# A change to a kernel

A Trainium2 kernel in raw Bass. Each change is traced through the code before it is run; then its result is given, and at the end why.

## The inputs

From the reference program:

~~~python
kernel_name = 'mk_sandwich_d2_jaxref_r8_98d689'
~~~

The reference program's inputs, by name, type and shape:

~~~text
L0_attn_batch: float32 [16, 512, 128]
L0_attn_W_qkv: float32 [128, 384]
L0_attn_u_qkv: float32 [384]
L0_attn_sigma_qkv: float32 [1]
L0_attn_W_proj: float32 [128, 128]
L0_attn_u_proj: float32 [128]
L0_attn_sigma_proj: float32 [1]
L0_ffn_W_gate: float32 [128, 8]
L0_ffn_W1: float32 [8, 128, 512]
L0_ffn_b1: float32 [8, 512]
L0_ffn_W2: float32 [8, 512, 128]
L0_ffn_b2: float32 [8, 128]
L1_attn_Wq: float32 [128, 128]
L1_attn_bq: float32 [128]
L1_attn_Wk: float32 [128, 128]
L1_attn_bk: float32 [128]
L1_attn_Wv: float32 [128, 128]
L1_attn_bv: float32 [128]
L1_attn_Wo: float32 [128, 128]
L1_attn_bo: float32 [128]
L1_attn_pos_emb: float32 [1, 8, 125]
L1_ffn_Win: float32 [128, 64]
L1_ffn_bin_: float32 [64]
L1_ffn_W1: float32 [64, 16]
L1_ffn_b1: float32 [64, 16]
L1_ffn_W2: float32 [64, 16]
L1_ffn_b2: float32 [64]
L1_ffn_Wout: float32 [64, 128]
L1_ffn_bout: float32 [128]
~~~

## The kernel

This version passes the check below. Parts that the changes do not touch are left out, as marked.

~~~python
import concourse.bass as bass
from concourse import mybir
from contextlib import ExitStack
F32 = mybir.dt.float32
BF16 = mybir.dt.bfloat16
ALU = mybir.AluOpType
ACT = mybir.ActivationFunctionType
AX = mybir.AxisListType
P = 128
S, N, D = 16, 512, 128
C = N // P
T = S * C
H, HD = 16, 8
SCALE = HD ** -0.5
EPS = 1e-5
E, HID = 8, 512
F = HID // P
PARTS = 6
KS = PARTS * HD
# ... lines 20 to 24 left out
LOWEST = -3.4028e38
class Ticks:
    def __init__(self, sem, base=0):
        self.sem, self.base, self.n = sem, base, 0
    def __call__(self, instruction, by=1):
# ... lines 30 to 33 left out
def await_(eng, passed, sem, value):
    eng.wait_ge(sem, value)
    eng.sem_inc(passed, 1)
def load_and_prepare(nc, a, t, sem):
# ... lines 38 to 42 left out
    def row(v, n):
        return v.rearrange("(o n) -> o n", o=1).broadcast_to([P, n])
    with ExitStack() as ctx:
# ... lines 46 to 72 left out
        attn_loads += [(pe_rep[:, :], a["L1_attn_pos_emb"][:, :, 0:NPOS + 2].broadcast_to([H, HD, NPOS + 2]))]
# ... lines 74 to 87 left out
        with nc.Block() as block:
# ... lines 89 to 99 left out
            def _(pool):
# ... lines 101 to 111 left out
                done(pool.affine_select(out=head_of[:, :], in_=head_of[:, :], compare_op=ALU.is_ge, fill=0.0,
                                        base=0, pattern=[[-HD, H]], channel_multiplier=1))
                pool.wait_ge(s_pool, done.value())
                done(pool.affine_select(out=head_of[:, :], in_=head_of[:, :], compare_op=ALU.is_ge, fill=0.0,
                                        base=HD - 1, pattern=[[HD, H]], channel_multiplier=-1))
# ... lines 117 to 121 left out
                pool.memset(t.v_ext[:, :, :, :, HD:HD + 1], 1.0)
# ... lines 123 to 154 left out
            def _(dve):
# ... lines 156 to 158 left out
                dve.tensor_tensor_reduce(junk[:, 0:384], t.w_qkv[:, :], u_row[:, :], 1.0, 0.0, ALU.mult, ALU.add,
                                         wu[:, 0:1]).then_inc(s_vec, 1)
                dve.tensor_tensor_reduce(up_row[:, :], t.w_proj[:, :], up_row[:, :], 1.0, 0.0, ALU.mult, ALU.add,
                                         wu[:, 1:2]).then_inc(s_vec, 1)
                dve.wait_ge(s_vec, 2)
                dve.tensor_tensor(junk2[:, :], wu[:, :], wu[:, :], ALU.mult)
                dve.tensor_scalar(wu_rep[:, 0, :], t.ones[:, :], wu[:, 0:1], None, ALU.mult).then_inc(s_vec, 1)
                dve.tensor_scalar(wu_rep[:, 1, :], t.ones[:, :], wu[:, 1:2], None, ALU.mult).then_inc(s_vec, 1)
# ... lines 167 to 170 left out
                done(dve.tensor_tensor(norms[:, 2:4], pc[:, 0:2], norms[:, 6:8], ALU.mult))
                dve.wait_ge(s_pool, 13)
                done(dve.tensor_tensor(sigma[:, :], norms[:, 4:6], sigma[:, :], ALU.mult))
                dve.wait_ge(s_vec, done.value())
                dve.tensor_scalar(t.w_qkv[:, :], t.w_qkv[:, :], sigma[:, 0:1], None, ALU.mult)
                done(dve.tensor_scalar(t.w_proj[:, :], t.w_proj[:, :], sigma[:, 1:2], None, ALU.mult))
# ... lines 177 to 179 left out
                mid(dve.scalar_tensor_tensor(tmp, pe_rep[:, 1:NPOS + 1], -2.0, pe_rep[:, 0:NPOS], ALU.mult, ALU.add))
                mid(dve.tensor_tensor(kink[:, 0:1], pe_rep[:, 1:2], pe_rep[:, 0:1], ALU.subtract))
                for k in range(NPOS):
                    col = kink[:, 2 * NPOS - 1 - k:2 * NPOS - k]
                    mid(dve.tensor_scalar(col, pe_rep[:, k:k + 1], float(k + 1), None, ALU.mult))
                dve.wait_ge(s_mid, mid.value())
                mid(dve.tensor_tensor(kink[:, 1:NPOS], tmp[:, 0:NPOS - 1], pe_rep[:, 2:NPOS + 1], ALU.add))
                for k in range(NPOS):
                    col = kink[:, 2 * NPOS - 1 - k:2 * NPOS - k]
                    mid(dve.scalar_tensor_tensor(col, pe_rep[:, k + 1:k + 2], float(-k), col, ALU.mult, ALU.add))
                dve.wait_ge(s_mid, mid.value())
                dve.wait_ge(s_pool, 8)
                done(dve.tensor_tensor(blocks[:, :, :], kink[:, :].unsqueeze(2).broadcast_to([P, 2 * NPOS, H]),
                                       head_of[:, :].unsqueeze(1).broadcast_to([P, 2 * NPOS, H]), ALU.mult))
                done(dve.tensor_scalar(bq_rep[:, :], t.ones[:, :], bq_col[:, 0:1], None, ALU.mult))
# ... lines 195 to 201 left out
                for odd in range(2):
                    half_of = slice(M2 * odd, M2 * odd + M2)
                    by_j = lambda v: v[half_of, :].rearrange("m (k two) -> m k two", two=2)[:, :, odd]
                    dve.tensor_copy(t.s_in[half_of, :], by_j(w1_in))
                    dve.scalar_tensor_tensor(t.b_in[half_of, :], by_j(w1_in), bin_col[half_of, 0:1], by_j(b1_in),
                                             ALU.mult, ALU.add)
                    dve.tensor_tensor(t.w_out[half_of, :, :], wout[half_of, :].unsqueeze(1).broadcast_to([M2, K2, D]),
                                      by_j(w2_in).unsqueeze(2).broadcast_to([M2, K2, D]), ALU.mult)
                dve.wait_ge(s_pe, 7)
                dve.tensor_tensor(t.b_out[:, :], pd[:, 224:225], bout_col[:, :], ALU.add).then_inc(s_vec, 1)
R = S // C
G = 4
XE = 4
GROUPS = C * R
# ... lines 216 to 223 stand in the diff
HIGH_AFTER = {(2, 3): 0, (4, 3): 1, (6, 3): 2, (8, 3): 3, (10, 3): 4, (12, 3): 5, (14, 3): 6}
def experts(nc, a, t, sem, sb, bank):
    class m:
        pass
    m.s_columns, m.s_biased = sem("weight_columns_summed"), sem("weights_with_bias")
    m.s_b1, m.s_means = sem("expert_biases_loaded"), sem("mean_weights_set")
    m.s_vec = sem("vector_step_experts")
    m.s_var_p, m.s_shift_p, m.s_rstd_p = sem("variances_gates"), sem("shifted_gates"), sem("inverse_dev_gates")
    m.s_var_e, m.s_shift_e, m.s_rstd_e = sem("variances_experts"), sem("shifted_experts"), sem("inverse_dev_experts")
    m.s_xnp = sem("rows_normalised_for_gates")
    m.s_gated, m.s_gexp, m.s_mask = sem("gates_shifted"), sem("gates_exp"), sem("mask_ready")
    m.s_mask_out, m.s_mask_lo, m.s_mask_hi = sem("mask_written"), sem("mask_spread_low"), sem("mask_spread_high")
    m.s_xt, m.s_xe = sem("expert_rows_ready"), sem("expert_rows_weighted")
    m.s_h, m.s_relu, m.s_y = sem("hidden_ready"), sem("relu_done"), sem("expert_product")
    m.s_total, m.s_y1, m.s_x1 = sem("experts_summed"), sem("experts_normalised"), sem("experts_added")
    m.passed = {k: sem("passed2_" + k) for k in ("vector", "scalar", "pool", "sync")}
    passed = m.passed
# ... lines 241 to 251 left out
    own = Ticks(m.s_vec)
# ... lines 253 to 288 left out
    def v_row_stats(dve, j):
# ... lines 290 to 294 left out
        for n in range(G):
            ins = dve.bn_aggr(mv_p[:, n, :], stats_p[:, n, :])
        ins.then_inc(m.s_var_p, 1)
    def p_root(pool, mv, r, shift, s_var, s_shift, s_rstd, j):
        await_(pool, passed["pool"], s_var, j + 1)
        pool.tensor_scalar(shift[:, :], mv[:, :, 0], -1.0, None, ALU.mult)
# ... lines 301 to 304 left out
        pool.tensor_tensor(shift[:, :], shift[:, :], r[:, :], ALU.mult).then_inc(s_rstd, 1)
# ... lines 306 to 313 left out
    def a_rows(act, j):
        await_(act, passed["scalar"], m.s_rstd_p, j + 1)
        for n in range(G):
            ins = act.activation(m.xn1[:, n, :], tile(j, n), ACT.Identity, scale=rstd_p[:, n:n + 1], bias=shift_p[:, n:n + 1])
        ins.then_inc(m.s_xnp, 1)
# ... lines 319 to 327 left out
    def v_gates(dve, j, bank, s_fill, fill, s_read):
# ... lines 329 to 334 left out
        dve.tensor_tensor(shifted[:, :, :], gate[:, :, :], top[:, :, 0:1].broadcast_to([P, G, E]), ALU.subtract)\
           .then_inc(m.s_gated, 1)
        own(dve.tensor_tensor(keep[:, :, :], gate[:, :, :], top[:, :, 1:2].broadcast_to([P, G, E]), ALU.is_ge))
# ... lines 338 to 341 left out
    def v_mask(dve, j):
        dve.wait_ge(m.s_gexp, j + 1)
        own(dve.tensor_tensor(gexp[:, :, :], gexp[:, :, :], keep[:, :, :], ALU.mult))
# ... lines 345 to 349 left out
        own(dve.tensor_scalar(gsum[:, :], gsum[:, :], 1.0 / E, None, ALU.mult))
        dve.wait_ge(m.s_vec, own.value())
        dve.tensor_tensor(gexp[:, :, :], gexp[:, :, :], gsum[:, :].unsqueeze(2).broadcast_to([P, G, E]), ALU.mult)\
# ... lines 353 to 361 left out
    mask_from = mask_scratch.rearrange("(o e) n -> o e n", o=1).broadcast_to([P, E, N])
# ... lines 363 to 382 left out
    def p_weighted_rows(pool, x):
        j, e = x // E, x % E
        if e == 0:
            await_(pool, passed["pool"], m.s_mask_lo, 16 * j + 16)
            await_(pool, passed["pool"], m.s_xt, j + 1)
        if e == E // 2:
            await_(pool, passed["pool"], m.s_mask_hi, 16 * j + 16)
        if x >= XE:
            await_(pool, passed["pool"], m.s_h, F * (x - XE + 1))
        pool.tensor_tensor(m.xe[:, x % XE, :], m.xn1_t[:, :], m.mask_all[:, e, :], ALU.mult).then_inc(m.s_xe, 1)
    def pe_hidden(pe, q, bank, freed):
        x, f = q // F, q % F
# ... lines 395 to 406 left out
    def pe_expert(pe, q, bank):
        j, k = q // (E * F), q % (E * F)
# ... lines 409 to 415 left out
        for n in range(G):
            mm = pe.matmul(bank[:, n * P:(n + 1) * P], m.hidden[:, q % 4, n * P:(n + 1) * P], t.w2[:, k, :],
                           start=False, stop=(k == E * F - 1), skip_group_check=True)
        mm.then_inc(m.s_y, 1)
    def a_total(act, j, bank):
        if j > 0:
            await_(act, passed["scalar"], m.s_x1, j)
        await_(act, passed["scalar"], m.s_y, E * F * (j + 1))
        act.activation(m.total[:, :, :], bank[:, :].rearrange("p (g d) -> p g d", g=G), ACT.Copy).then_inc(m.s_total, 1)
    def v_sum_stats(dve, j):
# ... lines 426 to 431 left out
        for n in range(G):
            ins = dve.bn_aggr(mv_e[:, n, :], stats_e[:, n, :])
        ins.then_inc(m.s_var_e, 1)
    def a_sum_scale(act, j):
        await_(act, passed["scalar"], m.s_total, j + 1)
        await_(act, passed["scalar"], m.s_rstd_e, j + 1)
        for n in range(G):
            ins = act.activation(m.total[:, n, :], m.total[:, n, :], ACT.Identity, scale=rstd_e[:, n:n + 1], bias=shift_e[:, n:n + 1])
        ins.then_inc(m.s_y1, 1)
# ... lines 441 to 447 left out
    m.d_mask_low, m.d_mask_high, m.a_expert_rows, m.p_weighted_rows = d_mask_low, d_mask_high, a_expert_rows, p_weighted_rows
# ... lines 449 to 463 left out
def causal_attention(nc, a, t, m, sem):
    scratch = {k: nc.dram_tensor("stack_" + k, [H, PARTS, HD, N], BF16, kind="Internal").ap() for k in "qk"}
# ... lines 466 to 482 left out
    passed = {k: sem("passed_" + k) for k in ("tensor", "vector", "scalar", "pool", "sync")}
# ... lines 484 to 502 left out
    with ExitStack() as ctx:
# ... lines 504 to 596 left out
        def pe_row(pe, b, par, first=False, late=False, last=False):
            late, gates = late or last, GATES_IN_ROW.get(b)
            for w in range(QUADS):
                for s in range(UNITS):
# ... lines 601 to 627 left out
                    if w == 3 and s == 0 and not late:
                        pe_project_in(pe, b + 2, 2, fill_no(b, "in2"))
                    if gates is not None and w == 0 and s == 4:
                        pe_fill_wait(pe, fill_no(b, "rows_turned"))
                        m.pe_turn_rows(pe, gates, misc, s_misc)
                    if gates is not None and w == 1 and s == 0:
                        pe_fill_wait(pe, fill_no(b, "gates"))
                        m.pe_gates(pe, misc, s_misc)
                    if gates is not None and w == 1 and s == 4:
                        pe_fill_wait(pe, fill_no(b, "mask"))
                        m.pe_mask(pe, gates, misc, s_misc)
                    if b == 1 and s in (0, 3):
                        m.pe_columns(pe, 2 * w + s // 3, h_bank)
# ... lines 641 to 647 stand in the diff
                    if w == 1 and s in (0, 1) and not first:
                        pe_project_out(pe, s, fill_no(b, f"out{s}"))
        def v_maxima(dve, b, w, s):
            if s == 0 and not (isinstance(b, int) and 4 * b + w < 2):
                dve.wait_ge(s_mparts, 4 * b + w - 1)
            dve.wait_ge(s_scores, 20 * b + 5 * w + s + 1)
            for kt, p, at in PIECES[s]:
                qt = NQ - 1 - kt
                width = (qt + 1) * P
                for e in range(2):
                    scores = s_bank[:, e, at:at + width]
                    ins = dve.tensor_tensor_reduce(scores, scores, t.causal[:, N - width:N], 1.0, LOWEST, ALU.add, ALU.max,
                                                   mx[:, w % 2, e, p, qt:qt + 1])
            ins.then_inc(s_tile_max, 1)
        def v_norm_outputs(dve, own, w, fill):
            dve.wait_ge(s_misc, fill + 1)
            tb = misc[:, :].rearrange("p (q g r) -> p q g r", q=NQ, g=4)
            own(dve.reciprocal(rden[:, :, :], tb[:, :, :, HD]))
            dve.wait_ge(s_vec, own.value())
            out = attn[:, :, 32 * w:32 * w + 32].rearrange("p q (g d) -> p q g d", d=HD)
            dve.tensor_tensor(out, tb[:, :, :, 0:HD], rden[:, :, :].unsqueeze(3).broadcast_to([P, NQ, 4, HD]),
                              ALU.mult).then_inc(s_misc_read, 1)
        def v_stats(dve, own, rows, st, m, which):
# ... lines 671 to 673 left out
            for c in range(NQ):
                ins = dve.bn_aggr(m[:, c, :], st[:, c, :])
            ins.then_inc(s_var[which], 1)
        def v_norm_in(dve, b):
# ... lines 678 to 680 left out
            for c in range(NQ):
                ins = dve.tensor_scalar(xn[:, c, :], x_t[:, c, b, :], mv[:, c, 0:1], rstd[:, c:c + 1],
                                        ALU.subtract, ALU.mult)
            ins.then_inc(s_xn, 1)
# ... lines 685 to 696 left out
        def v_out_add(dve, own, b):
            dve.wait_ge(s_rstd["out"], b + 1)
            for c in range(NQ):
                ins = dve.tensor_scalar(y[:, c, :], y[:, c, :], mv2[:, c, 0:1], rstd2[:, c:c + 1],
                                        ALU.subtract, ALU.mult)
            own(ins)
            dve.wait_ge(s_vec, own.value())
            dve.tensor_tensor(x_t[:, :, b, :], x_t[:, :, b, :], y[:, :, :], ALU.add).then_inc(s_row_done, 1)
        def v_row(dve, b, own, first=False, late=False, last=False):
            late, gates = late or last, GATES_IN_ROW.get(b)
            for w in range(QUADS):
                for s in range(UNITS):
# ... lines 709 to 737 left out
                    if item is not None and item >= E * F and item % (E * F) == 1:
                        m.v_sum_stats(dve, item // (E * F) - 1)
                    if item is not None and item >= E * F and item % (E * F) == 3:
                        m.v_sum_add(dve, item // (E * F) - 1)
# ... lines 742 to 767 left out
        def a_place_values(act, b, par):
# ... lines 769 to 771 left out
            act.activation(t.v_ext[:, par, :, :, 0:HD], misc[:, :].rearrange("p (c h d) -> p c h d", c=NQ, d=HD), ACT.Copy)\
# ... lines 773 to 783 left out
        def a_row(act, b, par, first=False, late=False, last=False):
            late, gates = late or last, GATES_IN_ROW.get(b)
            for w in range(QUADS):
                for s in range(UNITS):
# ... lines 788 to 815 left out
                    if item is not None and item >= E * F and item % (E * F) == 0:
                        m.a_total(act, item // (E * F) - 1, y_bank)
                    if item is not None and item >= E * F and item % (E * F) == 2:
                        m.a_sum_scale(act, item // (E * F) - 1)
                    if item is not None and item % (E * F) == 28:
                        m.a_expert_rows(act, item // (E * F) + 1)
                    if item is not None and item < EARLY_ITEMS:
                        m.a_relu(act, item, h_bank)
                    if first and s in (1, 3):
                        u = 2 * w + s // 3
                        act.dma_start(t.w1[:, u, :], a["L0_ffn_W1"][u]).then_inc(t.experts_loaded, 16)
                        act.dma_start(t.w2[:, F * u:F * u + F, :], a["L0_ffn_W2"][u].rearrange("(f p) d -> p f d", p=P))\
# ... lines 828 to 858 left out
        def p_row(pool, b, first=False, late=False, last=False):
            late, gates = late or last, GATES_IN_ROW.get(b)
            for w in range(QUADS):
                for s in range(UNITS):
# ... lines 863 to 877 left out
                    if gates == 0 and w == 2 and s == 4:
                        m.p_weighted_rows(pool, 0)
                    item = item_at(b, w, s)
                    if item is not None and item >= E * F and item % (E * F) == 1:
                        m.p_sum_root(pool, item // (E * F) - 1)
                    if item is not None and item % F == 2 and item < EARLY_ITEMS:
                        m.p_weighted_rows(pool, item // F + 1)
        def d_max_rows(sp, par, w, fill):
            await_(sp, passed["sync"], s_misc_read, fill + 2)
            for e in range(2):
                lo = 64 * e + KS
                sp.dma_start(t.q_stack[lo:lo + MR, par, 2 * w:2 * w + 2, :], mrows[2 * MR * NQ * e:2 * MR * NQ * (e + 1), w % 2, :])\
# ... lines 890 to 922 left out
        def pe_tail_items(pe, lo, hi):
            for q in range(EARLY_ITEMS + lo, EARLY_ITEMS + hi):
                m.pe_hidden(pe, q, h_bank, q)
                m.pe_expert(pe, q - 1, y_bank)
        def a_tail_items(act, lo, hi):
            for q in range(EARLY_ITEMS + lo, EARLY_ITEMS + hi):
# ... lines 929 to 932 left out
        with nc.Block() as block:
            @block.tensor
            def _(pe):
# ... lines 936 to 954 left out
                pe_tail_items(pe, 6, TAIL_ITEMS)
                m.pe_expert(pe, EARLY_ITEMS + TAIL_ITEMS - 1, y_bank)
# ... lines 957 to 978 left out
            def _(act):
# ... lines 980 to 991 left out
                a_tail_items(act, 6, TAIL_ITEMS)
            @block.gpsimd
            def _(pool):
                m.p_means(pool)
                p_rstd(pool, mv, rstd, "in", 0)
                p_parts(pool, 0, "q", fill_no(-1, "row0_in1"))
                p_parts(pool, 0, "k", fill_no(-1, "row0_in2"))
                p_rstd(pool, mv, rstd, "in", 1)
                p_parts(pool, 1, "q", fill_no(-1, "in1"))
                p_parts(pool, 1, "k", fill_no(-1, "in2"))
                p_split_maxima(pool, 0, 0, None)
                for b in range(S):
# ... lines 1004 to 1009 stand in the diff
                d_write(sp, 0, "q")
                d_write(sp, 0, "k")
                d_load(sp, 0, 0)
                m.d_biases(sp)
                await_(sp, passed["sync"], s_stack, 64)
                d_write(sp, 1, "q")
                d_write(sp, 1, "k")
                d_max_rows(sp, 0, 0, fill_no(-1, "max0"))
                all_rows(sp, d_row)
SUMMED_BY = 4
CUM = 4
LAST_EXPERT_STEP = 10
FRONT, MIDDLE, BACK, LAST = "front", "middle", "back", "last"
TURN_AT = {FRONT: 3, MIDDLE: 12, BACK: 18, LAST: 17}
SPREAD_AT = 6
INNER_AT = {FRONT: 4, MIDDLE: 14, BACK: 23, LAST: 18}
RESULT_AT = {FRONT: 13, MIDDLE: 24, BACK: 33, LAST: 28}
SUMS_AT, KINKS_AT, MIX_AT, PROJECT_AT = 3, (2, 4, 6, 9), (4, 5, 6, 8), 10
ATTEND_SLOTS = [0, 1, 2, 5, 6] + list(range(9, 28))
FRONT_ADD_AFTER, MIDDLE_STATS_AFTER = 3, 6
STEP_SLOTS = 46
# ... lines 1031 to 1041 stand in the diff
    def hidden_at(self, k):
        return self.first_item + self.slots.index(k) if k in self.slots else None
    def product_at(self, k):
        if not self.slots:
            return None
        behind = k - self.slots[-1]
        n = self.slots.index(k) if k in self.slots else self.items - 1 + behind if behind in (1, 2) else None
# ... lines 1049 to 1056 stand in the diff
        steps.append(Step(item + 32 + 24 * i, 24 if i < 10 else 16 if i == 10 else 0, summed=summed.get(i),
                          keys=R - 1 if i == 0 else None, late_keys=i + R if i < GROUPS - R else None, gates=gates.get(i),
                          attend=i if i < GROUPS else None, finish=i - 1 if i > 0 else None))
        if LAST_EXPERT_STEP < i < GROUPS:
            steps[-1].last_stages = {at: 3 * (i - LAST_EXPERT_STEP - 1) + n for n, at in enumerate((FRONT, MIDDLE, BACK))}
    steps[-1].last_stages = {LAST: GROUPS - 1}
    return steps
def experts_and_mixing(nc, a, t, m, sem, out):
    x_out = out.rearrange("s (c p) d -> p c s d", p=P)
    steps = all_steps()
    s_vec_k = sem("vector_step_keys")
    s_vec_m, s_vec_q = sem("vector_step_weights"), sem("vector_step_values")
    s_var1, s_shift1, s_rstd1, s_xn1 = sem("variances1"), sem("shifted1"), sem("inverse_dev1"), sem("rows_normalised1")
    s_var2, s_shift2, s_rstd2, s_xn2 = sem("variances2"), sem("shifted2"), sem("inverse_dev2"), sem("rows_normalised2")
    s_m1, s_m1_read = sem("bank_m1_filled"), sem("bank_m1_read")
# ... lines 1072 to 1086 left out
    passed = {k: sem("passed1_" + k) for k in ("vector", "scalar", "pool", "sync")}
    fills, fill_of = 0, {}
    for step in steps:
        for name, group in (("turn", step.keys), ("low", step.keys), ("high", step.keys),
                            ("rows_turned", step.gates), ("gates", step.gates), ("mask", step.gates),
                            ("turn", step.late_keys), ("low", step.late_keys), ("high", step.late_keys)):
            if group is not None:
                fills += 1
                fill_of[name, group] = fills
    with ExitStack() as ctx:
# ... lines 1097 to 1105 left out
        kept = sb("kept", [P, R, N])
        q = sb("q", [P, G, D])
        kinks = sb("kinks", [P, 2 * NPOS, G, H])
        prod = sb("prod", [P, S, D])
        logits, pos, acc = sb("logits", [P, S, G, H]), sb("pos", [P, S, G, H]), sb("acc", [P, S, G, H])
        kterm = logits
# ... lines 1112 to 1114 left out
        rstd_of, shift_of = sb("rstd_of", [P, GROUPS, G]), sb("shift_of", [P, GROUPS, G])
# ... lines 1116 to 1121 left out
        three_buffers = [prod[:, :, :], by_key(late[:, :, :]), spare, by_key(late[:, :, :])]
# ... lines 1123 to 1125 left out
        kterms += [prod[:, :, :].rearrange("p t c -> p (t c)")[:, n * S * G * H:(n + 1) * S * G * H] for n in range(2)]
# ... lines 1127 to 1135 left out
        def keys_of(g):
            return kv[:, S * (g // R % 2):S * (g // R % 2) + S, :]
        own_k, own_m, own_q = Ticks(s_vec_k), Ticks(s_vec_m), Ticks(s_vec_q)
        def pe_fill_wait(pe, name, group):
            pe.wait_ge(s_m1_read, fill_of[name, group])
        def pe_turn_keys(pe, g):
            pe_fill_wait(pe, "turn", g)
            pe.wait_ge(s_xn1, g + 1)
# ... lines 1144 to 1146 left out
        def pe_keys_values(pe, g, half):
            pe_fill_wait(pe, ("low", "high")[half], g)
            for j in range(2):
                n = 2 * half + j
                mm = pe.matmul(m1[:, j * 2 * D:(j + 1) * 2 * D], kept[:, g % R, n * P:(n + 1) * P], t.w_at[:, D:3 * D],
                               start=True, stop=True)
            mm.then_inc(s_m1, 1)
        def pe_queries(pe, i):
            if i > 1:
                pe.wait_ge(s_wsum_read, i - 1)
            for j in range(G):
                mm = pe.matmul(w_bank[:, j * P:(j + 1) * P], kept[:, i % R, j * P:(j + 1) * P], t.w_at[:, 0:D], start=True, stop=True)
            mm.then_inc(s_q, 1)
        def pe_kinks(pe, i, j):
            pe.wait_ge(s_k_read, 4 * i + j + 1)
            pe.matmul(k_bank[:, :], kept[:, i % R, j * P:(j + 1) * P], t.w_kink[:, :], start=True, stop=True).then_inc(s_k, 1)
        def pe_weight_sums(pe, i):
            pe.wait_ge(s_p, i)
            pe.wait_ge(s_q_read, min(i + 1, GROUPS))
# ... lines 1166 to 1185 left out
        def pe_project(pe, i):
            pe.wait_ge(s_mixed, i)
            pe.matmul(m2[:, :].rearrange("p (g d) -> p g d", g=G), m.ones_row[:, :],
                      t.b_o[0:1, :].unsqueeze(1).broadcast_to([1, G, D]), start=True, stop=False, skip_group_check=True)
# ... lines 1190 to 1193 left out
        def pe_turn_last(pe, i, g, at):
            bank = turn_bank(at)
            pe.wait_ge(s_xn2, g + 1)
            if at == FRONT:
                pe.wait_ge(m.s_relu, E * F * GROUPS)
                if g > 0:
                    pe.wait_ge(s_relu2, K2 * g)
            else:
                pe.wait_ge(s_k_read, min(4 * i + 5, 4 * GROUPS + 1))
# ... lines 1203 to 1216 left out
        def pe_turn_result(pe, g):
            pe.wait_ge(s_z, g + 1)
            if g == 0:
                pe.wait_ge(m.s_total, GROUPS)
# ... lines 1221 to 1234 left out
        def pe_step(pe, step):
            i = step.attend if step.attend is not None else GROUPS
            finish = step.finish is not None
            for k in range(STEP_SLOTS):
                if k == 15 and step.queries is not None:
                    pe_queries(pe, step.queries)
                if step.attend is not None:
                    if k in KINKS_AT:
                        pe_kinks(pe, i, KINKS_AT.index(k))
                if step.keys is not None:
                    if k == 7:
                        pe_turn_keys(pe, step.keys)
                    if k in (8, 9):
                        pe_keys_values(pe, step.keys, k - 8)
# ... lines 1249 to 1258 left out
                if step.late_keys is not None:
                    if k == 21:
                        pe_turn_keys(pe, step.late_keys)
                    if k in (23, 24):
                        pe_keys_values(pe, step.late_keys, k - 23)
                if finish:
# ... lines 1265 to 1272 left out
                for at, g in step.last_stages.items():
                    pe_last_stage(pe, i, g, at, k)
                hidden_item, product_item = step.hidden_at(k), step.product_at(k)
                if hidden_item is not None:
                    m.pe_hidden(pe, hidden_item, h_bank[hidden_item % 2], hidden_item - 1)
                if product_item is not None:
                    m.pe_expert(pe, product_item, y_bank)
        def v_stats(dve, own, rows, st, mv, s_var, s_rstd, before):
            if not (isinstance(before, int) and before == 0):
                await_(dve, passed["vector"], s_rstd, before)
            for j in range(G):
                own(dve.bn_stats(st[:, j, :], rows(j)))
            await_(dve, passed["vector"], own.sem, own.value())
            for j in range(G):
                ins = dve.bn_aggr(mv[:, j, :], st[:, j, :])
# ... lines 1288 to 1302 stand in the diff
                own(ins)
                dve.wait_ge(s_vec_m, own.value())
        def v_positions(dve, own, i):
            dve.wait_ge(s_tanh, 2 * i + 2)
            blocks = pos[:, :, :, :].rearrange("p (b k) g h -> p b k (g h)", k=CUM)
            for k in range(CUM - 2, -1, -1):
                own(dve.tensor_tensor(blocks[:, :, k, :], blocks[:, :, k, :], blocks[:, :, k + 1, :], ALU.add))
                dve.wait_ge(s_vec_m, own.value())
            for b in range(S // CUM - 2, -1, -1):
                own(dve.tensor_tensor(blocks[:, b, :, :], blocks[:, b, :, :],
                                      blocks[:, b + 1, 0, :].unsqueeze(1).broadcast_to([P, CUM, G * H]), ALU.add))
                dve.wait_ge(s_vec_m, own.value())
            dve.wait_ge(s_k_read, 4 * i + 5)
            own(dve.scalar_tensor_tensor(acc[:, :, :, :].rearrange("p t g h -> p (t g h)"),
                                         logits[:, :, :, :].rearrange("p t g h -> p (t g h)"), SCALE,
                                         kinks[:, NPOS:, :, :].rearrange("p t g h -> p (t g h)"), ALU.mult, ALU.add))
            dve.wait_ge(s_vec_m, own.value())
        def v_kink_term(dve, own, n):
            height = kinks[:, n, :, :].rearrange("p g h -> p (g h)").unsqueeze(1).broadcast_to([P, S - n, G * H])
            own(dve.scalar_tensor_tensor(kterms[n % 3][:, 0:(S - n) * G * H].rearrange("p (t g) -> p t g", g=G * H),
                                         pos[:, 0:S - n, :, :].rearrange("p t g h -> p t (g h)"), float(n), height,
                                         ALU.max, ALU.mult))
# ... lines 1325 to 1333 left out
        def v_softmax(dve, own, i):
# ... lines 1335 to 1339 left out
            dve.tensor_tensor(flat(acc), flat(acc), peak[:, :].unsqueeze(1).broadcast_to([P, S, G * H]), ALU.subtract)\
# ... lines 1341 to 1347 left out
        def v_mixture(dve, i):
            dve.wait_ge(s_inverse_t, i)
            dve.wait_ge(s_vsum, 4 * i + 1)
            dve.tensor_tensor(o_t[:, :], mix_bank[:, :], o_t[:, :], ALU.mult).then_inc(s_mixed, 1)
        def v_values(dve, own, i, j):
            values = keys_of(i - 1)[:, :, D:2 * D].rearrange("p t (h d) -> p t h d", d=HD)
            weights = acc[:, :, j, :].unsqueeze(3).broadcast_to([P, S, H, HD])
# ... lines 1355 to 1358 left out
            dve.tensor_tensor(weighted(i)[j].rearrange("p t (h d) -> p t h d", d=HD), weights, values, ALU.mult)\
# ... lines 1360 to 1366 left out
            g = i - 1
            dve.wait_ge(s_m2_read, i)
            own(dve.tensor_tensor(tiles(g), tiles(g), y2[:, :, :], ALU.add))
            await_(dve, passed["vector"], s_vec_q, own.value())
            v_stats2(dve, own, i, 2, row(g))
        def v_last_stats(dve, own, g):
            dve.wait_ge(s_z_turned, g + 1)
            v_stats(dve, own, lambda j: z_bank[:, j * P:(j + 1) * P], stats3, mv3, s_var3, s_rstd3, g)
        def v_last_add(dve, g):
            dve.wait_ge(s_y3, g + 1)
            dve.tensor_tensor(tiles(g), tiles(g), y3[g % 2][:, :, :], ALU.add).then_inc(s_x2, 1)
        def v_step(dve, step, before):
            i = step.attend if step.attend is not None else GROUPS
# ... lines 1380 to 1385 stand in the diff
                v_logits(dve, own_m, i, 0)
            if sum_first:
                m.v_sum_stats(dve, step.summed)
                m.v_sum_add(dve, step.summed)
            if keys is not None:
                if keys % R > 0:
                    dve.wait_ge(m.s_x1, group_of(keys) + 1)
                v_keys_stats(dve, keys)
            if step.summed is not None and not sum_first:
                m.v_sum_stats(dve, step.summed)
            if BACK in stages_before:
                v_last_stats(dve, own_q, stages_before[BACK])
            if finish:
                dve.wait_ge(s_p, i)
                v_values(dve, own_q, i, 0)
                if MIDDLE in stages_before:
                    v_last_add(dve, stages_before[MIDDLE])
                v_weight_sums(dve, own_q, i)
                v_values(dve, own_q, i, 1)
            if step.gates is not None:
                m.v_row_stats(dve, step.gates)
            if finish:
                v_values(dve, own_q, i, 2)
                v_values(dve, own_q, i, 3)
                if BACK in stages_before:
# ... lines 1411 to 1429 stand in the diff
                if step.late_keys % R > 0:
                    dve.wait_ge(m.s_x1, group_of(step.late_keys) + 1)
                v_keys_stats(dve, step.late_keys)
            if finish:
                v_mixed_add(dve, own_q, i)
            if step.gates is not None:
                m.v_gates(dve, step.gates, m1, s_m1, fill_of["gates", step.gates], s_m1_read)
            if attend:
                v_positions(dve, own_m, i)
            if step.gates is not None:
                m.v_mask(dve, step.gates)
            if attend:
                for n in range(NPOS):
                    v_kink(dve, own_m, n)
                    if FRONT in stages and n == FRONT_ADD_AFTER:
                        v_last_add(dve, stages[FRONT])
# ... lines 1446 to 1451 stand in the diff
        def a_copy(act, dst, bank, s_fill, fill, s_read):
            await_(act, passed["scalar"], s_fill, fill)
            act.activation(dst, bank, ACT.Copy).then_inc(s_read, 1)
        def a_keys_values(act, g, half):
            await_(act, passed["scalar"], s_m1, fill_of[("low", "high")[half], g])
            at = G * (g % (2 * R)) + 2 * half
            act.activation(kv[:, at:at + 2, :], m1[:, :].rearrange("p (g d) -> p g d", g=2), ACT.Copy).then_inc(s_m1_read, 1)
        def a_keys_rows(act, g):
            a_scale(act, s_rstd1, g + 1, row(g), m.xn1, rstd1, shift1).then_inc(s_xn1, 1)
        def a_kept_rows(act, g):
            if g >= R:
                act.wait_ge(s_k, 4 * (g - R + 1))
            await_(act, passed["scalar"], s_m1, fill_of["turn", g])
            act.activation(kept[:, g % R, :], m1[:, :], ACT.Copy, bias=1.0).then_inc(s_m1_read, 1)
# ... lines 1466 to 1471 left out
        def a_scale(act, s_rstd, number, rows, dst, r, shift):
            await_(act, passed["scalar"], s_rstd, number)
            for j in range(G):
                ins = act.activation(dst[:, j, :], rows(j), ACT.Identity, scale=r[:, j:j + 1], bias=shift[:, j:j + 1])
            return ins
# ... lines 1477 to 1492 left out
        def a_last_rows(act, g):
            if g == 1:
                act.wait_ge(m.s_x1, GROUPS)
# ... lines 1496 to 1507 left out
        def a_step(act, step, before):
            i = step.attend if step.attend is not None else GROUPS
            attend, finish, keys = step.attend is not None, step.finish is not None, step.keys
            stages, stages_before = step.last_stages, before.last_stages if before is not None else {}
            if step.summed == GROUPS - 1:
                m.a_total(act, step.summed, y_bank)
            for k in range(STEP_SLOTS):
                if k == (5 if step.sum_is_for_keys() else 8) and step.summed is not None:
                    m.a_sum_scale(act, step.summed)
                if k == 6 and keys is not None:
                    a_keys_rows(act, keys)
                if k == 7 and keys is not None:
                    a_kept_rows(act, keys)
                if k in (9, 10) and keys is not None:
                    a_keys_values(act, keys, k - 9)
                if k == 20 and step.late_keys is not None:
                    a_keys_rows(act, step.late_keys)
                if k == 22 and step.late_keys is not None:
                    a_kept_rows(act, step.late_keys)
                if k in (24, 25) and step.late_keys is not None:
                    a_keys_values(act, step.late_keys, k - 24)
                if k == 16 and step.queries is not None:
                    a_queries(act, step.queries)
                if k - 1 in KINKS_AT and attend:
# ... lines 1532 to 1534 left out
                if k == 10 and step.gates is not None:
                    a_copy(act, m.xn1_t2[:, :], m1[:, :], s_m1, fill_of["rows_turned", step.gates], s_m1_read)
                if k == SPREAD_AT and finish:
                    await_(act, passed["scalar"], s_inverse, i)
                    act.activation(o_t[:, :].rearrange("p (n d) -> p n d", d=HD),
                                   wsum[:, :].unsqueeze(2).broadcast_to([P, G * H, HD]), ACT.Copy).then_inc(s_widened, 1)
                if k == SPREAD_AT + 1 and finish:
                    await_(act, passed["scalar"], s_spread, i)
                    act.activation(o_t[:, :], m2[:, :], ACT.Copy).then_inc(s_inverse_t, 1)
                if k == 13 and finish:
                    a_scale(act, s_rstd2, 2 * i, lambda j: m2[:, j * P:(j + 1) * P], y2, rstd2, shift2).then_inc(s_m2_read, 1)
                if k == 14 and attend:
                    await_(act, passed["scalar"], s_lg, i + 1)
                    act.activation(pos[:, :, :, :], logits[:, :, :, :], ACT.Tanh, scale=0.5 * SCALE).then_inc(s_tanh, 1)
                    await_(act, passed["scalar"], s_tanh, 2 * i + 1)
                    act.activation(pos[:, :, :, :], pos[:, :, :, :], ACT.Copy, scale=0.5, bias=0.5).then_inc(s_tanh, 1)
                if k == 5 and BACK in stages_before:
                    a_last_rows(act, stages_before[BACK])
                if k == 15 and FRONT in stages:
                    a_last_rows(act, stages[FRONT])
                if k == 30 and MIDDLE in stages:
                    a_last_rows(act, stages[MIDDLE])
                for at, g in stages.items():
                    a_last_stage(act, g, at, k)
                if k == 15 and step.gates is not None:
                    m.a_gate_exp(act, step.gates)
# ... lines 1561 to 1569 stand in the diff
                if item is not None and item % (E * F) == 1 and item > EARLY_ITEMS + 1:
                    m.a_total(act, item // (E * F) - 1, y_bank)
            if attend:
                await_(act, passed["scalar"], s_shifted, i + 1)
                act.activation(acc[:, :, :, :], acc[:, :, :, :], ACT.Exp).then_inc(s_p, 1)
            if finish and not attend:
                a_last_rows(act, stages[LAST])
        def p_rstd(pool, mv, r, nm, s_var, s_pool, s_rstd, number):
            await_(pool, passed["pool"], s_var, number)
            pool.tensor_scalar(nm, mv[:, :, 0], -1.0, None, ALU.mult)
            pool.tensor_scalar(r, mv[:, :, 1], EPS, None, ALU.add).then_inc(s_pool, 1)
            await_(pool, passed["pool"], s_pool, 2 * number - 1)
            pool.tensor_tensor(r, r, t.minus_half[:, :], ALU.pow).then_inc(s_pool, 1)
            await_(pool, passed["pool"], s_pool, 2 * number)
            pool.tensor_tensor(nm, nm, r, ALU.mult).then_inc(s_rstd, 1)
# ... lines 1585 to 1588 left out
        def p_step(pool, step, before):
            i = step.attend if step.attend is not None else GROUPS
            finish, keys = step.finish is not None, step.keys
            stages, stages_before = step.last_stages, before.last_stages if before is not None else {}
            for k in range(STEP_SLOTS):
                if k == (2 if step.sum_is_for_keys() else 5) and step.summed is not None:
                    m.p_sum_root(pool, step.summed)
                if k == (5 if step.sum_is_for_keys() else 2) and keys is not None:
                    if keys > 0:
                        await_(pool, passed["pool"], s_xn1, keys)
                    p_rstd(pool, mv1, rstd1[:, :], shift1[:, :], s_var1, s_shift1, s_rstd1, keys + 1)
                if k == 6 and step.gates is not None:
                    m.p_row_root(pool, step.gates)
                if k == 3 and BACK in stages_before:
                    p_last_root(pool, stages_before[BACK])
# ... lines 1604 to 1610 stand in the diff
                        await_(pool, passed["pool"], s_m2_read, i - 1)
                    p_rstd(pool, mv2, rstd2[:, :], shift2[:, :], s_var2, s_shift2, s_rstd2, 2 * i - 1)
                if k == 15 and finish:
                    p_rstd(pool, mv2, rstd_of[:, i - 1, :], shift_of[:, i - 1, :], s_var2, s_shift2, s_rstd2, 2 * i)
                if k == 27 and MIDDLE in stages:
                    p_last_root(pool, stages[MIDDLE])
                if k == 27 and LAST in stages:
                    p_last_root(pool, stages[LAST])
                item = step.hidden_at(k)
                if item is not None:
                    x = item // F
                    if item == step.first_item and item % (E * F) == 0 and before is not None and before.gates == x // E:
                        m.p_weighted_rows(pool, x)
                        m.p_weighted_rows(pool, x + 1)
                    if item % F == 0 and (x + 2) % E > 1:
                        m.p_weighted_rows(pool, x + 2)
                    if item % (E * F) == 30 and item < E * F * (GROUPS - 1) and step.gates != x // E + 1:
                        m.p_weighted_rows(pool, x + 1)
                        m.p_weighted_rows(pool, x + 2)
        def d_out(sp, g):
            await_(sp, passed["sync"], s_x2, g + 1)
            sp.dma_start(x_out[:, g // R, G * (g % R):G * (g % R) + G, :], tiles(g)).then_inc(s_out, 16)
        def d_step(sp, step):
            if step.gates is not None:
                m.d_mask_low(sp, step.gates, s_m1_read, fill_of["mask", step.gates] + 1)
# ... lines 1636 to 1638 left out
        with nc.Block() as block:
            @block.tensor
            def _(pe):
                pe.sem_inc(s_y2, 4)
                for step in steps:
                    pe_step(pe, step)
            @block.vector
            def _(dve):
                for before, step in zip([None] + steps, steps):
                    v_step(dve, step, before)
            @block.scalar
            def _(act):
                for s, n in ((s_m1_read, 1), (s_k_read, 1), (s_vsum, 1), (s_rstd2, 1)):
                    act.sem_inc(s, n)
                for before, step in zip([None] + steps, steps):
                    a_step(act, step, before)
            @block.gpsimd
            def _(pool):
                for before, step in zip([None] + steps, steps):
                    p_step(pool, step, before)
            @block.sync
            def _(sp):
                for step in steps:
                    d_step(sp, step)
                sp.wait_ge(s_out, 16 * GROUPS)
def build(nc, a, out):
    with ExitStack() as ctx:
# ... lines 1666 to 1675 left out
        t.w_gate, t.w1, t.w2 = sb("w_gate", [P, E]), sb("w1", [P, E, HID]), sb("w2", [P, E * F, D])
# ... lines 1677 to 1682 left out
        m = experts(nc, a, t, sem, sb, ctx.enter_context(nc.psum_tensor("experts_bank", [P, 512], F32)))
# ... lines 1684 to 1721 left out
~~~

## The check

Each version is built for the chip and then run in the instruction-level simulator with its race detector on. The run must end, and the outputs must be finite and agree with the reference within bounds. A version can fail by a data race, a semaphore race, a deadlock, NaN or inf, wrong values, a read of memory that it has not written, or a refusal by the build. The simulator fills memory that was never written with NaN and refuses most reads of bytes that still belong to an earlier tile.

## Change 1, to the kernel above

~~~diff
--- before.py
+++ after.py
@@ -216,8 +216,10 @@
 ORDER = [(0, 1), (1, 1), (0, 2), (0, 3), (1, 2), (1, 3)] + [(c, r) for c in (2, 3) for r in range(1, R)]
 ROWS_FIRST = 4
 EARLY = 6
-EARLY_ITEMS = 4 * E * EARLY + 20
-TAIL_ITEMS = 12
+EARLY_ITEMS = 4 * E * EARLY + 16
+TAIL_ITEMS = 9
+GATE_ITEMS = 7
+GATE_SLOTS = [0, 1, 2, 11, 13, 16, 22]
 FIRST_ITEM_QUAD = 4 * 2 + 3
 ITEM_UNITS = (0, 1, 2, 3)
 GATES_IN_ROW = {2: 0, 3: 1, 5: 2, 7: 3, 9: 4, 11: 5, 13: 6}
@@ -641,7 +643,7 @@
                     if b == 2 and w == 0 and s in (0, 3):
                         m.pe_attention_columns(pe, s // 3, h_bank)
                     item = item_at(b, w, s)
-                    if item is not None and 0 < item <= EARLY_ITEMS:
+                    if item is not None and 0 < item < EARLY_ITEMS:
                         m.pe_expert(pe, item - 1, y_bank)
                     if item is not None and item < EARLY_ITEMS:
                         m.pe_hidden(pe, item, h_bank, item)
@@ -1004,6 +1006,7 @@
                     p_row(pool, b, first=(b == 0), late=(b == S - 2), last=(b == S - 1))
                 m.p_weighted_rows(pool, EARLY_ITEMS // F + 1)
                 m.p_weighted_rows(pool, EARLY_ITEMS // F + 2)
+                m.p_weighted_rows(pool, EARLY_ITEMS // F + 3)
                 p_rstd(pool, mv2, rstd2, "out", S - 1)
             @block.sync
             def _(sp):
@@ -1031,11 +1034,12 @@
 def group_of(keys):
     return ROWS_FIRST + ORDER.index(divmod(keys, R))
 class Step:
-    def __init__(self, first_item=None, items=0, summed=None, keys=None, late_keys=None, gates=None, attend=None, finish=None):
+    def __init__(self, first_item=None, items=0, summed=None, keys=None, late_keys=None, gates=None, attend=None, finish=None,
+                 slots=None):
         self.first_item, self.items, self.summed, self.keys = first_item, items, summed, keys
         self.gates, self.attend, self.finish = gates, attend, finish
         self.last_stages, self.late_keys = {}, late_keys
-        self.slots = (ATTEND_SLOTS if attend is not None else list(range(items)))[:items]
+        self.slots = (slots or (ATTEND_SLOTS if attend is not None else list(range(items))))[:items]
         self.queries = 0 if keys == 2 else attend + 1 if attend is not None and attend < GROUPS - 1 else None
     def sum_is_for_keys(self):
         return self.summed is not None and self.keys is not None and self.keys % R > 0 and group_of(self.keys) == self.summed
@@ -1049,8 +1053,9 @@
         return None if n is None or n < 2 else self.first_item + n - 2
 def all_steps():
     item = EARLY_ITEMS + TAIL_ITEMS
-    steps = [Step(item, 0, keys=0, gates=7), Step(item, 16, summed=6, keys=1, gates=8),
-             Step(item + 16, 16, keys=2)]
+    steps = [Step(item, GATE_ITEMS, late_keys=0, gates=7, slots=GATE_SLOTS)]
+    item += GATE_ITEMS
+    steps += [Step(item, 16, summed=6, keys=1, gates=8), Step(item + 16, 16, keys=2)]
     gates = {0: 9, 1: 10, 3: 11, 4: 12, 5: 13, 7: 14, 8: 15}
     summed = {0: 7, 2: 8, 3: 9, 4: 10, 6: 11, 7: 12, 8: 13, 10: 14, 11: 15}
     for i in range(GROUPS + 1):
@@ -1288,15 +1293,15 @@
             ins.then_inc(s_var, 1)
         def v_keys_stats(dve, g):
             v_stats(dve, own_k, row(g), stats1, mv1, s_var1, s_rstd1, g)
-        def v_logits(dve, own, i, j):
+        def v_logits(dve, own, i, j, lo=0, hi=S):
             if j == 0:
                 dve.wait_ge(s_q_read, i + 1)
-            keys = keys_of(i)[:, :, 0:D]
-            own(dve.tensor_tensor(prod[:, :, :], q[:, j, :].unsqueeze(1).broadcast_to([P, S, D]), keys, ALU.mult))
+            keys = keys_of(i)[:, lo:hi, 0:D]
+            own(dve.tensor_tensor(prod[:, lo:hi, :], q[:, j, :].unsqueeze(1).broadcast_to([P, hi - lo, D]), keys, ALU.mult))
             dve.wait_ge(s_vec_m, own.value())
-            ins = dve.tensor_reduce(logits[:, :, j, :], prod[:, :, :].rearrange("p t (h d) -> p t h d", d=HD),
+            ins = dve.tensor_reduce(logits[:, lo:hi, j, :], prod[:, lo:hi, :].rearrange("p t (h d) -> p t h d", d=HD),
                                     AX.X, ALU.add)
-            if j == G - 1:
+            if j == G - 1 and hi == S:
                 ins.then_inc(s_lg, 1)
                 dve.wait_ge(s_lg, i + 1)
             else:
@@ -1380,6 +1385,7 @@
             attend, finish, keys = step.attend is not None, step.finish is not None, step.keys
             stages, stages_before = step.last_stages, before.last_stages if before is not None else {}
             sum_first = step.sum_is_for_keys()
+            first_key = G * (R - 1) if attend and not finish else 0
             if attend and finish:
                 if i % R == 0:
                     dve.wait_ge(s_m1_read, fill_of["high", i + R - 1] + 1)
@@ -1411,19 +1417,19 @@
                     v_last_add(dve, stages_before[BACK])
             if attend and not finish:
                 dve.wait_ge(s_m1_read, fill_of["high", i + R - 1] + 1)
-                v_logits(dve, own_m, i, 0)
+                v_logits(dve, own_m, i, 0, first_key)
             if attend:
-                v_logits(dve, own_m, i, 1)
+                v_logits(dve, own_m, i, 1, first_key)
             if step.summed is not None and not sum_first:
                 m.v_sum_add(dve, step.summed)
-            if attend:
-                v_logits(dve, own_m, i, 2)
             if finish:
                 v_mixture(dve, i)
             if attend:
-                v_logits(dve, own_m, i, 3)
+                v_logits(dve, own_m, i, 2, first_key)
             if finish:
                 v_mixed_stats(dve, own_q, i)
+            if attend:
+                v_logits(dve, own_m, i, 3, first_key)
             if FRONT in stages:
                 v_last_stats(dve, own_q, stages[FRONT])
             if step.late_keys is not None:
@@ -1446,6 +1452,10 @@
                     if MIDDLE in stages and n == MIDDLE_STATS_AFTER:
                         v_last_stats(dve, own_q, stages[MIDDLE])
                 v_softmax(dve, own_m, i)
+            if step.keys == R - 2:
+                dve.wait_ge(s_m1_read, fill_of["high", R - 2] + 1)
+                for j in range(G):
+                    v_logits(dve, own_m, 0, j, 0, G * (R - 1))
             if finish and not attend:
                 v_last_stats(dve, own_q, stages[LAST])
                 v_last_add(dve, stages[LAST])
@@ -1561,9 +1571,11 @@
                 if k == 20 and step.gates is not None:
                     m.a_mask(act, m1, s_m1, fill_of["mask", step.gates], s_m1_read)
                 item = step.hidden_at(k)
-                if item is not None and k == 0 and before is not None and before.items == 0:
+                if item == step.first_item and item is not None and item % (E * F) == 0 and before is not None \
+                        and before.gates == item // (E * F):
                     m.a_expert_rows(act, item // (E * F))
-                if item is not None and item % (E * F) == 28 and item < E * F * (GROUPS - 1):
+                if item is not None and item % (E * F) == 28 and item < E * F * (GROUPS - 1) \
+                        and step.gates != item // (E * F) + 1:
                     m.a_expert_rows(act, item // (E * F) + 1)
                 if item is not None:
                     m.a_relu(act, item, h_bank[item % 2])
@@ -1604,7 +1616,8 @@
                 if k == 13 and FRONT in stages:
                     p_last_root(pool, stages[FRONT])
                 if k == 13 and step.late_keys is not None:
-                    await_(pool, passed["pool"], s_xn1, step.late_keys)
+                    if step.late_keys > 0:
+                        await_(pool, passed["pool"], s_xn1, step.late_keys)
                     p_rstd(pool, mv1, rstd1[:, :], shift1[:, :], s_var1, s_shift1, s_rstd1, step.late_keys + 1)
                 if k == 11 and finish:
                     if i > 1:
~~~

### Trace

1. The hunks, in order.
- Constants: `EARLY_ITEMS` 212 to 208, `TAIL_ITEMS` 12 to 9, new `GATE_ITEMS = 7` and `GATE_SLOTS`.
- `pe_row`: `item <= EARLY_ITEMS` becomes `<`; touches `y_bank`.
- Pool, end of the first block: one more `p_weighted_rows`; touches `m.xe`, `s_xe`.
- `Step`: a `slots` argument.
- `all_steps`: step 0 gets 7 items and `late_keys=0` in place of `keys=0`; renumbers the m1 fills.
- `v_logits`: key range `lo:hi`; touches `prod`, `logits`, `s_lg`, `s_vec_m`.
- `v_step`: `first_key`, a new order of logits, mixture and mixed stats, and early logits when `step.keys == R - 2`.
- `a_step`: conditions for `a_expert_rows`; touches `m.xn1_t`, `xn1_t2`.
- `p_step`: a guard on the `s_xn1` wait.

2. Item count. Before: 212 + 12 = 224. After: 208 + 9 + 7 = 224. `item += GATE_ITEMS` makes `item` 224, so step 1 starts at 224, step 2 at 240 and attend step i at 256 + 24i, as before. No item is lost or doubled here.

3. Does an expert product run twice at the join? `FIRST_ITEM_QUAD` is 11 of 64 quads with 4 units each, so 212 positions appear available and item 208 can now occur in a row. With `<=`, `pe_expert(207)` would run there and again in the tail at q = 208. With `<`, the row ends at product 206, the tail does 207 to 215, and `m.pe_expert(pe, EARLY_ITEMS + TAIL_ITEMS - 1, y_bank)` does 216. Leftover items 208 to 211 have remainders 16 to 19 modulo 32, which miss 0, 1, 2, 3 and 28; hidden, relu and pool are bounded by `EARLY_ITEMS`. The earlier tail calls (lines 936 to 954) are left out; the printed call covers 6 to 8. Closed by `<`.

4. Weighted rows. Row item 206 gives x = 52. After the rows come 52 + 1, 52 + 2 and 52 + 3, thus 53, 54 and 55. For 55 the wait is `s_h` at 4 * 52 = 208, met by hidden items 0 to 207, all in the rows. In step 0, item 220 has x = 55 and (57 % 8) = 1, not above 1, so nothing; item 222 has x//E + 1 = 7 = `step.gates`, so nothing. At 224 `before.gates` is 7, giving 56 and 57, then 58. Each index once, in order.

5. Step 0 items on their slots: 217 to 223 at k = 0, 1, 2, 11, 13, 16, 22. `product_at`: k = 2 gives n = 2, item 217; 11, 13, 16, 22 give 218 to 221; k = 23 and 24 give n = 7 and 8, items 222 and 223. All products exist. Can PE and scalar wait on each other? Product 220 at k = 16 needs the relu at scalar k = 11; product 222 at k = 23 needs scalar k = 16; product 223 at k = 24 needs scalar k = 22, after `a_kept_rows`, which needs PE k = 21. Low keys at PE k = 23 need that same scalar copy. Each wait points to an earlier slot. `hidden` has 4 slots: item 221 reuses that of 217, whose product stands at k = 2.

6. The sum of group 6 now spans both blocks in `y_bank`. The old code already read `y_bank` for `a_total(6)` at item 225, after products written in the first block, so it is the same bank. `item > EARLY_ITEMS + 1` still selects 225 and not 193. Start flags come with k = 0 at item 192; nothing in step 0 restarts the group.

7. Fills of m1. Step 0: rows_turned 1, gates 2, mask 3, turn 4, low 5, high 6. The table lists late keys after gates, and PE issues late keys at 21, 23, 24; the scalar mask read is at k = 20. The gate lines of PE (1249 to 1258) are left out, but attend steps with gates and late keys use the same k values. `m.xn1`: gate rows are written first, then `a_keys_rows(0)` at k = 20. Is PE still reading? `a_copy` at k = 10 awaits `s_m1` of rows_turned, so that read is over. In step 1, k = 6 overwrites `xn1` after scalar k = 22 awaited the turn.

8. Late key 0 statistics: `v_stats` skips its wait for 0, and the pool guard drops a wait for value 0. `mv1` is written by vector, then `s_var1` reaches 1 for `p_rstd` with number 1. Step 1 awaits `s_xn1` at 1 before touching `rstd1`. Ordered.

9. `a_expert_rows` calls. Item 220: gates 7 equals 7, skipped; done at 224, as `before.gates` is 7. 252 does 8, 284 does 9, 316 does 10. Item 348 sits in step i = 3 with gates 11: skipped, is group 11 lost? Step i = 4 starts at 352 = 11 * 32 with `before.gates` 11, so it runs there. 380 does 12, 412 does 13; 444 in i = 7 with gates 14 is skipped and 448 does 14; 476 does 15. Every group occurs once. The pool rule already skipped 350 and 446 likewise and awaits `s_xt`. Does the later place deadlock? Scalar reaches i = 4, k = 0 after the softmax of i = 3, which needs nothing from PE's step 4. `xn1_t2` is overwritten only at k = 10, after `a_copy` awaits `s_m1` of rows_turned. The waits inside `a_expert_rows` are left out.

10. Early logits in step 2. Keys 0, 1, 2 fill `kv` slots 0 to 11. Fill of high 2 is 15 (step 1 takes 7 to 12, step 2 takes 13 to 15). `s_m1_read` starts at 1, so a wait for 16 means fill 15 was read; PE awaits every earlier read before refilling, so no later increment can replace a missing one. Queries: `queries` is 0 when `keys == 2`, with PE at k = 15 and scalar at k = 16; `v_logits` waits `s_q_read` at 1. Does a missing `s_lg` matter? For j = 3 with hi = 12 the `else` branch follows, whose body is partly unprinted; in the passing code it served j = 0 to 2 before `prod` was rewritten. Step i = 0 then does slots 12 to 15 after fill high 3, and its last reduce raises `s_lg` to 1. Tanh reads all 16 slots; both parts stand before it on vector with waits. `q` is replaced at scalar k = 16, after `s_lg` at k = 14. `prod` and `logits` have no other printed use before i = 0.

11. The reorder. `v_mixture` needs `s_inverse_t` (scalar k = 7) and `s_vsum`. `v_mixed_stats` needs PE's project at k = 10, which waits `s_mixed`, already raised. Does project depend on logits 3? Apart from vector itself, only scalar k = 14 awaits `s_lg`; PE up to 10 needs scalar up to about 10. The rstd at scalar k = 13 now comes sooner. Could `prod` still be read by PE as a weighted buffer? Logits 1 keeps its place after `v_values` 3, and logits 2 and 3 now stand after the `s_vsum` wait. No cycle.

12. Weighing. No printed line breaks. The riskiest new access is the early read of `kv` slots 0 to 11 with the write of `logits`, closed by `dve.wait_ge(s_m1_read, fill_of["high", R - 2] + 1)` and the `s_q_read` wait. Remaining doubt lies in the left-out waits of `a_expert_rows` and the tail calls. The forecast is a pass.

Verdict before the run: it passes the check (chance of passing: 83 in 100).

### Result

The version passed the check.

## Why change 1 passed

A near version failed with a data race:

~~~text
PsumBankConflict: PSUM bank conflict (core 0): Activation READ(experts_bank) and the earlier PE WRITE(experts_bank) both use PSUM bank 0, partitions 0-31, and nothing orders them: the earlier instruction is PE instruction #5450 and engine Activation is only synchronized with PE instructions through #5446.
Prior Instruction I-17250 :  PE Matmult out=[dt.float32@experts_bank_set+384:[[512, 128], [1, 128]]] in=[dt.float32@w2_set+3968:[[4096, 128], [1, 128]], dt.float32@hidden_set+1920:[[2048, 128], [1, 128]]] start_tensor_calc=False stop_tensor_calc=True tile_size=(128, 128) tile_position=(0, 0)  update:S[expert_product]++1
[cut]
~~~

From that version to this one:

~~~diff
--- before.py
+++ after.py
@@ -644,5 +644,5 @@
                         m.pe_attention_columns(pe, s // 3, h_bank)
                     item = item_at(b, w, s)
-                    if item is not None and 0 < item <= EARLY_ITEMS:
+                    if item is not None and 0 < item < EARLY_ITEMS:
                         m.pe_expert(pe, item - 1, y_bank)
                     if item is not None and item < EARLY_ITEMS:
~~~

The version holds because each expert product is issued exactly once. With `EARLY_ITEMS` at 208, the rows' 53 × 4 = 212 likely positions contain item 208. `if item is not None and 0 < item < EARLY_ITEMS:` ends the row products at 206, and `m.pe_expert(pe, q - 1, y_bank)` in the tail starts at 207. At the old value of 212 no row likely held item 212, so `<=` was harmless there.

The near version differs only in `<=`, so product 207 ran twice, each run ending in `mm.then_inc(m.s_y, 1)`. `await_(act, passed["scalar"], m.s_y, E * F * (j + 1))` asks for 288 at `j` = 8, which product 286 then already reached, and `a_total` could read the bank while product 287 was being written.

The message fits. The PE write reads `w2` at 3968 = 31 × 128 and `hidden` at 1920 = 3 × 512 + 384, with stop set. That is `k` = 31, slot 3, `n` = 3, likely item 287. Adding product 207 twice would also spoil the sum (not run).

The deciding rule comes from the code's count and the message. The Trainium skill's PSUM page says the chip raises an error for such an overlap.

The trace in hindsight. The forecast was right. Step 3 decided it: the row would end at product 206 and the tail would start at 207, "Closed by `<`". The near run confirms the double product that it described, though the trace did not foresee that its first symptom would be the early `a_total` read.

One remark is false: step 10 calls the `else` body of `v_logits` partly unprinted, but `own(ins)` and `dve.wait_ge(s_vec_m, own.value())` stand in full in the kernel after the lines shown in the diff. They order the reduce, so the step's conclusion stands. Recounts agree: 208 + 9 + 7 = 224, `s_h` at 208 for row 55, and fill 15 with a wait for 16.

Step 6's start flags rested on left-out lines, as did step 11's "PE up to 10 needs scalar up to about 10". Doubts about `a_expert_rows` and the earlier tail calls are settled for the simulator only.

To carry over. When a change moves the boundary between two loops that share a counted semaphore, check that the item at the boundary is issued once; an extra increment lets a later count-based wait pass early.
